# A change to a kernel

A Trainium2 kernel in raw Bass. Each change is traced through the code before it is run; then its result is given, and at the end why.

## The inputs

From the reference program:

~~~python
kernel_name = 'mk_recurrent_d1_jaxref_r8_e1f749'
~~~

The reference program's inputs, by name, type and shape:

~~~text
L0_attn_hidden_states: float32 [4, 256, 512]
L0_attn_in_proj_w: float32 [18560, 512]
L0_attn_conv_w: float32 [10240, 1, 4]
L0_attn_conv_b: float32 [10240]
L0_attn_dt_bias: float32 [128]
L0_attn_D: float32 [128]
L0_attn_norm_w: float32 [8192]
L0_attn_out_proj_w: float32 [512, 8192]
L0_ffn_gate_w: float32 [16, 512]
L0_ffn_u: float32 [896, 512]
L0_ffn_g: float32 [896, 512]
L0_ffn_d: float32 [512, 896]
~~~

## The kernel

This version passes the check below. Parts that the changes do not touch are left out, as marked.

~~~python
from contextlib import ExitStack
import numpy as np
import concourse.bass as bass
from concourse import mybir
ALU = mybir.AluOpType
ACT = mybir.ActivationFunctionType
F32 = mybir.dt.float32
F32R = mybir.dt.float32r
U32 = mybir.dt.uint32
P = 128
T = 1024
H = 512
KT = H // P
NH, HD = 128, 64
G = 8
GH = NH // G
NTT = T // P
NX = 10
NGP = 8
NOP = 8
GROUP_PIECES = NX + NGP + NOP
NE, FI = 16, 56
NF = NE * FI // P
NCP = NX * 5
EPS = 1e-5
STG = 4
WXS = 3
PHASE1 = [[("x", 0, m) for m in range(3, NX)], [("x", 1, m) for m in range(3, NX)]]
GATE_PIECES = [("g", 0, i) for i in range(NGP)]
OUT_PIECES = [("o", 0, i) for i in range(NOP)]
SEQ = []
for _i, _x in enumerate(PHASE1[0]):
    SEQ += [_x, GATE_PIECES[_i]]
SEQ += [GATE_PIECES[7]]
SEQ += OUT_PIECES + [("x", 1, m) for m in range(3)]
SEQ += PHASE1[1]
SEQ += [("x", 2, m) for m in range(3)]
POS = {p: i for i, p in enumerate(SEQ)}
NPIECE = len(SEQ)
assert NPIECE % STG == 0
DTV = 4 + 2 * G
INIT = 12
AHEAD = 3
C_ID, C_TRI, C_NGT, C_A, C_IOTA, C_RC, CW = 0, 128, 512, 640, 768, 784, 784 + 1024
def constants():
    c = np.zeros((P, CW), np.float32)
    i = np.arange(P)
    le = (i[:, None] <= i[None, :]).astype(np.float32)
    c[:, C_ID:C_ID + P] = np.eye(P)
    c[:, C_TRI:C_TRI + 3 * P] = np.concatenate([le, np.ones((P, P)), le], 1)
    c[:, C_NGT:C_NGT + P] = -(i[:, None] > i[None, :]).astype(np.float32)
    c[:, C_A:C_A + NH] = -(np.arange(NH) + 1)
    c[:, C_IOTA:C_IOTA + NE] = np.arange(NE)
    rc = np.zeros((P, 2, 4, P), np.float32)
    for part in range(2):
        for h in range(4):
            rc[2 + 4 * part + h, :, h, :] = -1.0
    c[:, C_RC:C_RC + 1024] = rc.reshape(P, 1024)
    return c
def selector():
    return (np.arange(NE)[:, None] == np.arange(NE * FI)[None, :] // FI).astype(np.float32)
def build(nc, hid, wstream, wdt, cparams, nweight, dtb, dvec, rw, consts, sel, out):
    with ExitStack() as ctx:
        def sb(name, shape, dt=F32):
            return ctx.enter_context(nc.sbuf_tensor(name, shape, dt))
        def psum(name, shape):
            return ctx.enter_context(nc.psum_tensor(name, shape, F32))
        def sem(name):
            return ctx.enter_context(nc.semaphore(name))
        cs_rows = nc.dram_tensor("cs_rows", [2, NTT, NH, P], F32).ap()
        cs_cols = nc.dram_tensor("cs_cols", [4, 2, NH, 3, P], F32).ap()
        dt_scr = nc.dram_tensor("dt_scr", [P, G, 2, P], F32).ap()
# ... lines 73 to 80 left out
        wo_lo = sb("wo_lo", [P, NOP, H], F32R)
        acc = sb("acc", [P, NTT, H])
        xdt = sb("xdt", [P, 4, GH * HD])
        bc = sb("bc", [P, 2, H])
        gm = sb("gm", [P, 2, 3, P])
        decay = sb("decay", [P, 2, 3, 4, P])
        rowt = [sb(f"rowt{i}", [NE, 2, 4, P], F32R) for i in range(2)]
        colt = [sb(f"colt{i}", [10, 3, P], F32R) for i in range(2)]
        conv = sb("conv", [P, 3, H])
        th = sb("th", [P, 2, H])
        xc = sb("xc", [P, 2, H])
        yg = sb("yg", [P, 2, 2, GH * HD])
        yT_hi = sb("yT_hi", [P, NOP, P], F32R)
        yT_lo = sb("yT_lo", [P, NOP, P], F32R)
        cst = sb("cst", [P, C_A])
        dtg = sb("dtg", [P, 2, NTT, GH])
        cpar = sb("cpar", [P, NCP])
        cps = sb("cps", [P, NX, 5])
        nwt = sb("nwt", [P, NOP])
        junk = sb("junk", [P, H], mybir.dt.bfloat16)
        ssq = sb("ssq", [P, 2, 2, 2])
        msq = sb("msq", [P, 2, 2])
        rstd = sb("rstd", [P, 2, 2])
        mhalf = sb("mhalf", [P, NTT])
        st6 = sb("st6", [P, NTT, 6])
        mv2 = sb("mv2", [P, NTT, 2])
        ident_b = sb("ident_b", [P, P], mybir.dt.bfloat16)
        mask_b = sb("mask_b", [P, P], mybir.dt.bfloat16)
        ident = cst[:, C_ID:C_ID + P]
        tri3 = cst[:, C_TRI:C_TRI + 3 * P]
        ngt = cst[:, C_NGT:C_NGT + P]
        pj = [psum(f"pj{i}", [P, H]) for i in range(2)]
        seg = psum("seg", [P, 3, H])
        xbank = [pj[0][:, :], pj[1][:, :], seg[:, 2, :]]
        gbank = [pj[1][:, :], pj[0][:, :]]
        yb = psum("yb", [P, H])
        tb = psum("tb", [P, H])
        ob = psum("ob", [P, H])
        fbank = [[pj[0][:, :], pj[1][:, :]], [seg[:, 0, :], seg[:, 1, :]]]
        tbank = [tb[:, :], yb[:, :], ob[:, :]]
        names = """consts tail pw xn_st xn_v xn_p xn xn_T xT_hi xT_lo wdt_hi wdt_lo pdt dt_raw dt_T z sp_a sp_e sp_l dtv dt_scr cs_p
            cs_hi cs_lo scr init hi lo cpar cps nw dtload pj tap conv tanh silu xt xdt bc_prod gm
            segs exp w y xD u sg yg sq ms rstd yT yhi ylo o acc frl rt_q rt_c rt_p rt_e rt_d rt_x rt_s rt_T
            rt_hi rt_lo selr fp fth fa fhi flo fo fot fr outs xre""".split()
        S = {n: sem("s_" + n) for n in names}
        s_load = [sem(f"s_load{i}") for i in range(STG)]
        s_hid = [sem(f"s_hid{i}") for i in range(NTT)]
        s_rc = [sem(f"s_rc{i}") for i in range(2)]
        def grown(g, half, per, k):
            return g * (2 * per) + (half * per + k)
        def at(g, half, per, k):
            return grown(g, half, per, k) + 1
        def pieces_until(g, p):
            if p[0] == "x" and p[1] == 0 and p[2] < AHEAD:
                return g * NPIECE + (p[2] + 1)
            return g * NPIECE + (AHEAD + POS[p] + 1)
        def piece_source(g, p):
            kind, half, i = p
            if kind == "x":
                return (g + half // 2) * GROUP_PIECES + i
            return g * GROUP_PIECES + (i + (NX if kind == "g" else NX + NGP))
        def piece_dest(p, hi_lo):
            kind, _, i = p
            if kind == "x":
                return (wx_hi, wx_lo)[hi_lo][:, i % WXS].rearrange("p k c -> p (k c)")
            if kind == "g":
                return (wg_hi, wg_lo)[hi_lo][:, i // KT, i % KT, :]
            return (wo_hi, wo_lo)[hi_lo][:, i, :]
        FFN0 = G * GROUP_PIECES
        K0 = AHEAD + G * NPIECE - AHEAD
        FSEQ = [("x", 0, i) for i in range(2 * NF)] + [("o", 0, i) for i in range(NF)] \
            + [("x", 1, i) for i in range(2 * NF)]
        FPOS = {p: i for i, p in enumerate(FSEQ)}
        def f32(ap):
            return ap.bitcast(F32)
        block = ctx.enter_context(nc.Block())
        dA = decay[:, 0].rearrange("p b h l -> p (b h l)")[:, 0:NTT * NH].rearrange("p (t h) -> p t h", t=NTT)
        dtall = xdt[:, 0]
        tmp1 = xdt[:, 1]
# ... lines 160 to 190 left out
        def _(sp):
            for i in range(NTT):
                nc.sync.dma_start(acc[:, i, :], hid[i * P:(i + 1) * P, :]).then_inc(s_hid[i], 16)
                if i == 0:
                    nc.sync.dma_start(cst[:, :], consts[:, 0:C_A]).then_inc(S["consts"], 16)
# ... lines 196 to 210 left out
            sp.wait_ge(S["scr"], 8 * 16)
            sp.wait_ge(S["init"], INIT)
            def load_piece(g, p):
                k = AHEAD + POS[p]
                sp.wait_ge(S["lo"], g * NPIECE + max(k - STG + 1, 1))
                nc.sync.dma_start(stg[:, k % STG, :],
                                  wstream[bass.ds(piece_source(g, p), 1)].rearrange("o p c -> (o p) c")
                                  ).then_inc(s_load[k % STG], 16)
            def load_exponents(g, half, n):
                b, q = n // 4, n % 4
                bb = 2 * half + b
                sp.wait_ge(S["segs"], at(g, half, 8, max(n - 1, 0)))
                h0 = g * GH + 4 * q
                nc.sync.dma_start(f32(rowt[n % 2][0:2]), cs_rows[:, 2 * bb:2 * bb + 2, bass.ds(h0, 4), :]
                                  ).then_inc(s_rc[n % 2], 16)
                for part in range(2):
                    nc.sync.dma_start(f32(colt[n % 2][2 + 4 * part:6 + 4 * part]),
                                      cs_cols[bb, part, bass.ds(h0, 4), :, :]).then_inc(s_rc[n % 2], 16)
            with nc.sync.Fori(0, G) as g:
                for half in range(2):
# ... lines 231 to 233 left out
                    for p in SEQ[lo:hi]:
                        load_piece(g, p)
                        if half == 0 and p == SEQ[3]:
                            sp.wait_ge(S["dt_scr"], 16)
                            sp.wait_ge(S["xD"], at(g, 0, 8, 0))
                            nc.sync.dma_start(dtg[:, :, :, :].rearrange("p a t h -> p (a t h)"),
                                              dt_scr[:, bass.ds(g, 1)].rearrange("p o a x -> p (o a x)")
                                              ).then_inc(S["dtload"], 16)
                    if half == 0:
                        sp.wait_ge(S["ylo"], at(g, 0, 8, 4))
                        nc.sync.dma_start(nwt[:, :], nweight[bass.ds(g, 1)].rearrange("o p c -> (o p) c")
                                          ).then_inc(S["nw"], 16)
# ... lines 246 to 257 left out
            sp.wait_ge(S["y"], at(G, 0, 8, 0))
            nc.sync.dma_start(rw_raw, rw).then_inc(S["frl"], 16)
            nc.sync.dma_start(selraw, sel).then_inc(S["frl"], 16)
            nc.sync.dma_start(iota, consts[:, C_IOTA:C_IOTA + NE]).then_inc(S["frl"], 16)
            sp.wait_ge(S["xD"], at(G, 0, 8, 0))
            for i in range(NTT):
                nc.sync.dma_start(xdt[:, i // 2, (i % 2) * H:(i % 2 + 1) * H], hid[i * P:(i + 1) * P, :]
# ... lines 265 to 270 left out
            for i in range(NTT):
                sp.wait_ge(S["fr"], 3 * (i + 1))
                nc.sync.dma_start(out[i * P:(i + 1) * P, :], acc[:, i, :]).then_inc(S["outs"], 16)
            sp.wait_ge(S["outs"], 16 * NTT)
        @block.tensor
        def _(pe):
            for name in "pj xt bc_prod segs y yT o".split():
                nc.tensor.sem_inc(S[name], 1)
            def product(dst, hi_w, lo_w, hi_x, lo_x, first, last):
                nc.tensor.matmul(dst, hi_w, hi_x, start=first, stop=False)
                nc.tensor.matmul(dst, hi_w, lo_x, start=False, stop=False)
                return nc.tensor.matmul(dst, lo_w, hi_x, start=False, stop=last)
# ... lines 283 to 313 left out
            pe.wait_ge(S["cs_lo"], 3)
            pe.wait_ge(S["init"], INIT)
            def x_chunk(g, half, m):
                pe.wait_ge(S["lo"], pieces_until(g, ("x", half, m)))
                if m < 2:
                    pe.wait_ge(S["sg"], at(g, half, 8, 0))
                elif m == 2:
                    pe.wait_ge(S["exp"], at(g, half, 8, 0))
                else:
                    pe.wait_ge(S["conv"], at(g, half, 3 * NX, 3 * (m - 2)))
# ... lines 324 to 328 left out
            def x_turn(g, half, j):
                pe.wait_ge(S["silu"], at(g, half, NX, j + 3))
                if j == 0:
                    pe.wait_ge(S["u"], at(g, half, 8, 0))
                else:
                    pe.wait_ge(S["xdt"], at(g, half, 8, j))
                for t in range(4):
                    mm = nc.tensor.transpose(yb[:, t * P:(t + 1) * P], xc[:, j % 2, t * P:(t + 1) * P], ident)
                mm.then_inc(S["xt"], 1)
            def bc_products(g, half):
                pe.wait_ge(S["silu"], at(g, half, NX, 2))
                pe.wait_ge(S["exp"], at(g, half, 8, 0))
                for b in range(2):
                    t0 = 2 * b * P
                    nc.tensor.matmul(seg[:, b, 0:2 * P], bc[:, 0, t0:t0 + P], bc[:, 1, t0:t0 + 2 * P],
                                     start=True, stop=True)
                    mm = nc.tensor.matmul(seg[:, b, 2 * P:3 * P], bc[:, 0, t0 + P:t0 + 2 * P],
                                          bc[:, 1, t0 + P:t0 + 2 * P], start=True, stop=True)
                mm.then_inc(S["bc_prod"], 1)
            def exponents(g, half, n):
                if n == 0:
                    pe.wait_ge(S["gm"], at(g, half, 2, 2))
                    pe.wait_ge(S["conv"], at(g, half, 3 * NX, 27))
                pe.wait_ge(S["exp"], at(g, half, 8, n))
                pe.wait_ge(s_rc[n % 2], grown(g, half, 4 * 48, 48 * (n // 2 + 1)))
                for blk in range(3):
                    masked = blk != 1
                    mm = nc.tensor.matmul(seg[:, blk, :], colt[n % 2][:, blk, :],
                                          rowt[n % 2][0:10, min(blk, 1)].rearrange("k h l -> k (h l)"),
                                          start=True, stop=not masked)
                    if masked:
                        mm = nc.tensor.matmul(seg[:, blk, :].rearrange("p (h l) -> p h l", h=4), ident_b[:, :],
                                              mask_b[:, :].unsqueeze(1).to_broadcast([P, 4, P]),
                                              start=False, stop=True)
                mm.then_inc(S["segs"], 1)
            def gate_chunk(g, half, n):
                o, t = (n // 2) % 2, 4 * half + 2 * (n // 4) + n % 2
                if half == 0 and n in (0, 2):
                    pe.wait_ge(S["lo"], pieces_until(g, ("g", 0, 4 * o + 3)))
                if n < 2:
                    pe.wait_ge(S["conv"], at(g, half, 3 * NX, 3 * (8, 10)[n]))
                else:
                    pe.wait_ge(S["sg"], at(g, half, 8, n - 1))
                for k in range(KT):
                    mm = product(gbank[n % 2], xT_hi[:, k, t * P:(t + 1) * P], xT_lo[:, k, t * P:(t + 1) * P],
                                 wg_hi[:, o, k, :], wg_lo[:, o, k, :], k == 0, k == KT - 1)
                mm.then_inc(S["pj"], 1)
            def scan(g, half, n):
                b, q = n // 4, n % 4
                pe.wait_ge(S["w"], at(g, half, 8, n + 1))
                if n == 0:
                    pe.wait_ge(S["xdt"], at(g, half, 8, 8))
                else:
                    pe.wait_ge(S["u"], at(g, half, 8, n))
                for h in range(4):
                    cols = slice((4 * q + h) * HD, (4 * q + h + 1) * HD)
                    o0, o1 = slice(h * HD, (h + 1) * HD), slice(256 + h * HD, 256 + (h + 1) * HD)
                    nc.tensor.matmul(yb[:, o0], decay[:, n % 2, 0, h, :], xdt[:, 2 * b, cols], start=True, stop=True)
                    nc.tensor.matmul(yb[:, o1], decay[:, n % 2, 1, h, :], xdt[:, 2 * b, cols], start=True, stop=False)
                    mm = nc.tensor.matmul(yb[:, o1], decay[:, n % 2, 2, h, :], xdt[:, 2 * b + 1, cols],
                                          start=False, stop=True)
                mm.then_inc(S["y"], 1)
            def y_turn(g, half, b, done, c, r):
                if r == 0 and c == 0:
                    pe.wait_ge(S["yg"], at(g, half, 8, 4 if done else 0))
                pe.wait_ge(S["ylo"], at(g, half, 8, done + 2 * c + r))
                for i in range(4):
                    col = (4 * r + i) * P
                    mm = nc.tensor.transpose(tb[:, i * P:(i + 1) * P], yg[:, b, c, col:col + P], ident)
                mm.then_inc(S["yT"], 1)
            def out_proj(g, half, done, c, ks=range(NOP)):
                if ks[0] == 0:
                    pe.wait_ge(S["ylo"], at(g, half, 8, done + 2 * c + 2))
                    pe.wait_ge(S["acc"], at(g, half, 4, done // 2 + c))
                    if half == 0 and done:
                        pe.wait_ge(S["lo"], pieces_until(g, ("o", 0, 7)))
                for k in ks:
                    mm = product(ob[:, :], yT_hi[:, k, :], yT_lo[:, k, :], wo_hi[:, k, :], wo_lo[:, k, :],
                                 k == 0, k == NOP - 1)
                if ks[-1] == NOP - 1:
                    mm.then_inc(S["o"], 1)
# ... lines 410 to 443 left out
            pe.wait_ge(S["rt_lo"], 1)
            pe.wait_ge(S["exp"], at(G, 0, 8, 0))
            for i in range(2):
                tok = slice(i * H, (i + 1) * H)
                for k in range(KT):
                    mm = product(seg[0:NE, i, :], rwh[:, k, :], rwl[:, k, :], xT_hi[:, k, tok], xT_lo[:, k, tok],
                                 k == 0, k == KT - 1)
                mm.then_inc(S["rt_q"], 1)
            def experts_in(half, f, part):
                i = 2 * f + part
# ... lines 454 to 456 left out
                if e == 0:
                    pe.wait_ge(S["sg"], at(G, 0, 8, 0))
                if e >= 2:
                    pe.wait_ge(S["fa"], 3 * (e - 2) + 1 + part)
# ... lines 461 to 464 left out
            for c in range(2):
                y_turn(G, 0, 1, 0, c, 0)
                if c == 0:
                    pe.wait_ge(S["rt_c"], 2)
                    pe.wait_ge(S["u"], at(G, 0, 8, 0))
                    for i in range(NTT):
                        mm = nc.tensor.transpose(yb[:, i * NE:(i + 1) * NE],
                                                 xc[0:NE, i // 4, (i % 4) * P:(i % 4 + 1) * P], ident[0:NE, 0:NE])
                    mm.then_inc(S["rt_p"], 1)
                    experts_in(0, 0, 0)
                y_turn(G, 0, 1, 0, c, 1)
# ... lines 476 to 478 left out
            def expert_weights():
                pe.wait_ge(S["rt_s"], 1)
                pe.wait_ge(S["exp"], at(G, 0, 8, 0))
                for i in range(NTT):
                    mm = nc.tensor.transpose(seg[0:NE, i // 4, (i % 4) * P:(i % 4 + 1) * P], wr[:, i, :], ident)
                mm.then_inc(S["rt_T"], 1)
                pe.wait_ge(S["rt_hi"], 2)
                pe.wait_ge(S["rt_lo"], 2)
                pe.wait_ge(S["selr"], 1)
            for half in range(2):
# ... lines 489 to 500 left out
                pe.wait_ge(S["flo"], NF * (half + 1))
                pe.wait_ge(S["acc"], at(G, 0, 4, 2))
                if half == 0:
                    pe.wait_ge(S["lo"], K0 + FPOS[("o", 0, NF - 1)] + 1)
# ... lines 505 to 513 left out
        def _(act):
# ... lines 515 to 531 left out
            act.wait_ge(S["sp_a"], 1)
            nc.scalar.activation(tmp2, tmp1, ACT.Exp, scale=-1.0).then_inc(S["sp_e"], 1)
            act.wait_ge(S["sp_e"], 1)
            nc.scalar.activation(tmp1, tmp2, ACT.Ln, bias=1.0).then_inc(S["sp_l"], 1)
# ... lines 536 to 540 left out
            def split_hi(g, p, need_pj=None, need_o=None):
                k = AHEAD + POS[p]
                act.wait_ge(s_load[k % STG], g * (16 * NPIECE // STG) + 16 * (k // STG + 1))
                if need_pj is not None:
                    act.wait_ge(S["pj"], need_pj)
                if need_o is not None:
                    act.wait_ge(S["o"], need_o)
                nc.scalar.activation(piece_dest(p, 0), stg[:, k % STG, :], ACT.Copy).then_inc(S["hi"], 1)
            act.wait_ge(S["dtv"], DTV)
            nc.scalar.dma_start(dt_scr, drg).then_inc(S["dt_scr"], 16)
            act.wait_ge(S["init"], INIT)
            act.wait_ge(S["cs_hi"], 3)
            act.wait_ge(S["scr"], 8 * 16)
            def tap(g, half, m):
                act.wait_ge(S["pj"], at(g, half, 18, m + 1))
                act.wait_ge(S["silu"], at(g, half, NX, max(m - 2, 0)))
                if half == 0 and m == 0:
                    act.wait_ge(S["cps"], g + 1)
                nc.scalar.activation(conv[:, m % 3, :], xbank[m % 3], ACT.Identity,
                                     bias=cps[:, m, 4:5], scale=cps[:, m, 3:4]).then_inc(S["tap"], 1)
            def x_tanh(g, half, m):
                act.wait_ge(S["conv"], at(g, half, 3 * NX, 3 * (m + 1)))
                if m < 2:
                    act.wait_ge(S["yg"], at(g, half, 8, 0))
                else:
                    act.wait_ge(S["silu"], at(g, half, NX, m - 1))
                nc.scalar.activation(th[:, m % 2, :], conv[:, m % 3, :], ACT.Tanh).then_inc(S["tanh"], 1)
            def gate_tanh(g, half, n):
                act.wait_ge(S["pj"], at(g, half, 18, NX + n + 1))
                if n < 2:
                    act.wait_ge(S["silu"], at(g, half, NX, 9 + n))
                else:
                    act.wait_ge(S["yg"], at(g, half, 8, n - 1))
                nc.scalar.activation(th[:, n % 2, :], gbank[n % 2], ACT.Tanh, scale=0.5).then_inc(S["tanh"], 1)
            def decays(g, half, n):
                act.wait_ge(S["segs"], at(g, half, 8, n + 1))
                act.wait_ge(S["y"], at(g, half, 8, max(n - 1, 0)))
                nc.scalar.activation(decay[:, n % 2].rearrange("p b h l -> p (b h l)"),
                                     seg[:, :, :].rearrange("p b c -> p (b c)"), ACT.Exp).then_inc(S["exp"], 1)
            def square(g, half, n):
                b, o, c = n // 4, (n // 2) % 2, n % 2
                act.wait_ge(S["yg"], at(g, half, 8, n + 1))
                act.wait_ge(S["ms"], at(g, half, 4, 2 if b else 0))
                act.wait_ge(S["sq"], at(g, half, 8, n))
                nc.scalar.activation(junk[:, :], yg[:, b, c, o * H:(o + 1) * H], ACT.Square,
                                     accum_out=ssq[:, b, c, o:o + 1]).then_inc(S["sq"], 1)
            def y_hi(g, half, done, c, r):
                act.wait_ge(S["yT"], at(g, half, 8, done + 2 * c + r + 1))
                act.wait_ge(S["o"], at(g, half, 4, done // 2 + c))
                if half == 0 and done == 4:
                    act.wait_ge(S["nw"], 16 * g + 16)
                for i in range(4):
                    k = 4 * r + i
                    ins = nc.scalar.activation(yT_hi[:, k, :], tb[:, i * P:(i + 1) * P], ACT.Copy,
                                               scale=nwt[:, k:k + 1])
                ins.then_inc(S["yhi"], 1)
            with nc.scalar.Fori(0, G) as g:
                for half in range(2):
                    todo = list(SEQ[(0, 26)[half]:(15, 33)[half]])
                    tap(g, half, 0)
                    for m in range(NX):
                        for p in todo[:1]:
                            split_hi(g, p, need_pj=at(g, half, 18, p[2] - WXS + 1 if p[0] == "x" else 0))
# ... lines 604 to 634 left out
                    square(g, half, 7)
            act.wait_ge(S["frl"], 48)
            act.wait_ge(S["sg"], at(G, 0, 8, 0))
            nc.scalar.activation(rwh.rearrange("p k e -> p (k e)"), rw_raw, ACT.Copy).then_inc(S["rt_hi"], 1)
            act.wait_ge(S["xt"], at(G, 0, 8, 0))
            for i in range(2):
                act.wait_ge(S["rt_q"], i + 1)
                nc.scalar.activation(xc[0:NE, i, :], seg[0:NE, i, :], ACT.Copy).then_inc(S["rt_c"], 1)
            y_hi(G, 0, 0, 0, 0)
            y_hi(G, 0, 0, 0, 1)
            act.wait_ge(S["rt_d"], 1)
            nc.scalar.activation(le, le, ACT.Exp).then_inc(S["rt_e"], 1)
            y_hi(G, 0, 0, 1, 0)
            y_hi(G, 0, 0, 1, 1)
            def ffn_split(kind, half, j):
                k = K0 + FPOS[(kind, half, j)]
                act.wait_ge(s_load[k % STG], 16 * (k // STG + 1))
                if kind == "x" and (half or j >= WXS):
                    prev = 2 * NF * half + j - WXS if j >= WXS else 2 * NF - 1
                    act.wait_ge(S["fp"], 3 * (prev // 2) + prev % 2 + 1)
                nc.scalar.activation(piece_dest((kind, 0, j), 0), stg[:, k % STG, :], ACT.Copy).then_inc(S["hi"], 1)
            act.wait_ge(S["yg"], at(G, 0, 8, 0))
            for half in range(2):
                for f in range(NF):
                    e = half * NF + f
                    act.wait_ge(S["fp"], 3 * e + 1)
                    if e >= 1:
                        act.wait_ge(S["fa"], 3 * e)
                    nc.scalar.activation(th[:, 0, :], fbank[e % 2][0], ACT.Tanh, scale=0.5).then_inc(S["fth"], 1)
                    if e == 0:
                        act.wait_ge(S["rt_T"], 1)
                        act.wait_ge(S["o"], at(G, 0, 4, 2))
                        nc.scalar.activation(wT_hi[:, :], seg[0:NE, 0:2, :].rearrange("p b c -> p (b c)"), ACT.Copy
# ... lines 668 to 689 left out
        def _(pool):
# ... lines 691 to 698 left out
            def split_lo(k_value, p, k):
                pool.wait_ge(S["hi"], k_value)
                nc.gpsimd.tensor_tensor(piece_dest(p, 1), stg[:, k % STG, :], f32(piece_dest(p, 0)),
                                        ALU.subtract).then_inc(S["lo"], 1)
            nc.gpsimd.memset(f32(wo_hi[:, 1:, :]), 0.0).then_inc(S["init"], 1)
            nc.gpsimd.memset(f32(wo_lo[:, 1:, :]), 0.0).then_inc(S["init"], 1)
            pool.wait_ge(S["xn_T"], NTT)
            nc.gpsimd.memset(acc[:, :, :], 0.0).then_inc(S["init"], 1)
            for k in range(AHEAD):
                split_lo(k + 1, ("x", 0, k), k)
            pool.wait_ge(S["dtv"], 3)
            pool.wait_ge(S["wdt_lo"], 1)
            nc.gpsimd.memset(yg[:, 1, :, :], 0.0).then_inc(S["init"], 1)
            pool.wait_ge(S["init"], INIT)
            def d_term(g, half, b, o):
                pool.wait_ge(S["xdt"], at(g, half, 8, 8))
                pool.wait_ge(S["yT"], at(g, half, 8, 4 if b else 0))
                pool.wait_ge(S["sq"], at(g, half, 8, 0))
                for c in range(2):
                    src = xdt[:, 2 * b + c, o * H:(o + 1) * H].rearrange("p (h d) -> p h d", d=HD)
                    r = dtg[:, 1, 4 * half + 2 * b + c, 8 * o:8 * o + 8].unsqueeze(2).to_broadcast([P, 8, HD])
                    nc.gpsimd.tensor_tensor(yg[:, b, c, o * H:(o + 1) * H].rearrange("p (h d) -> p h d", d=HD),
                                            src, r, ALU.mult).then_inc(S["xD"], 1)
            def inverse_rms(g, half, b):
                first = b == 1
                pool.wait_ge(S["ms"], at(g, half, 4, 2 if first else 4))
                pool.wait_ge(S["acc"], at(g, half, 4, 0))
                nc.gpsimd.tensor_tensor(rstd[:, b, :], msq[:, b, :], mhalf[:, 0:2], ALU.pow
                                        ).then_inc(S["rstd"], 1)
            with nc.gpsimd.Fori(0, G) as g:
                for half in range(2):
# ... lines 730 to 756 left out
        def _(dve):
            for name in "conv silu xdt gm w u sg yg ms ylo acc".split():
                nc.vector.sem_inc(S[name], 1)
            nc.vector.memset(ssq[:, :, :, :], 0.0).then_inc(S["init"], 1)
            nc.vector.memset(nwt[:, :], 1.0).then_inc(S["init"], 1)
            def tile_stats(i):
                dve.wait_ge(s_hid[i], 16)
                nc.vector.bn_stats(st6[:, i, :], acc[:, i, :]).then_inc(S["xn_st"], 1)
                dve.wait_ge(S["xn_st"], 2 * i + 1)
                nc.vector.bn_aggr(mv2[:, i, :], st6[:, i, :]).then_inc(S["xn_st"], 1)
                dve.wait_ge(S["xn_st"], 2 * i + 2)
                nc.vector.tensor_scalar(mv2[:, i, 1:2], mv2[:, i, 1:2], EPS, None, ALU.add).then_inc(S["xn_v"], 1)
            def tile_normalize(i):
                dve.wait_ge(S["xn_p"], i + 2)
                nc.vector.tensor_scalar(acc[:, i, :], acc[:, i, :], mv2[:, i, 0:1], mv2[:, i, 1:2],
                                        ALU.subtract, ALU.mult).then_inc(S["xn"], 1)
            def tile_lo(i):
                dve.wait_ge(S["xT_hi"], i + 1)
                sl = slice(i * P, (i + 1) * P)
                nc.vector.tensor_tensor(xT_lo[:, :, sl], tbank[i % 3].rearrange("p (k t) -> p k t", k=KT),
                                        f32(xT_hi[:, :, sl]), ALU.subtract).then_inc(S["xT_lo"], 1)
            for i in range(NTT + 3):
                if i < NTT:
                    tile_stats(i)
                if 1 <= i <= NTT:
                    tile_normalize(i - 1)
                if i >= 3:
                    tile_lo(i - 3)
            dve.wait_ge(S["wdt_hi"], 1)
            nc.vector.tensor_tensor(wo_lo[:, 0, :], wdt_raw, f32(wo_hi[:, 0, :]), ALU.subtract
                                    ).then_inc(S["wdt_lo"], 1)
            dve.wait_ge(S["consts"], 16)
            nc.vector.tensor_copy(ident_b[:, :], ident).then_inc(S["init"], 1)
            nc.vector.tensor_scalar(mask_b[:, :], tri3[:, 0:P], 1e9, -1e9, ALU.mult, ALU.add).then_inc(S["init"], 1)
            dve.wait_ge(S["tail"], 64)
            for i in range(2):
                nc.vector.tensor_copy(rowt[i][0:10].rearrange("k c h l -> k (c h l)"), rcr).then_inc(S["init"], 1)
                nc.vector.tensor_scalar(colt[i][:, :, :].rearrange("k c l -> k (c l)"), rcr[:, 0:3 * P], 0.0, 1.0,
                                        ALU.mult, ALU.add).then_inc(S["init"], 1)
            for i in range(2):
                dve.wait_ge(S["dt_T"], i + 1)
                nc.vector.tensor_tensor(dtall[:, 512 * i:512 * i + 512].rearrange("p (t h) -> p t h", t=4),
                                        seg[:, i, :].rearrange("p (t h) -> p t h", t=4),
                                        dtb_t.unsqueeze(1).to_broadcast([P, 4, NH]), ALU.add).then_inc(S["z"], 1)
            dve.wait_ge(S["sp_l"], 1)
            dve.wait_ge(S["z"], 2)
            nc.vector.scalar_tensor_tensor(out=tmp2, in0=dtall, scalar=0.0, in1=tmp1, op0=ALU.max, op1=ALU.add
                                           ).then_inc(S["dtv"], 1)
            dve.wait_ge(S["dtv"], 1)
            nc.vector.tensor_scalar(tmp1, tmp2, 0.001, 100.0, ALU.max, ALU.min).then_inc(S["dtv"], 1)
            dve.wait_ge(S["dtv"], 2)
            nc.vector.tensor_tensor(dA, tmp1.rearrange("p (t h) -> p t h", t=NTT),
                                    extra[:, 0:NH].unsqueeze(1).to_broadcast([P, NTT, NH]), ALU.mult
                                    ).then_inc(S["dtv"], 1)
            for i in range(3):
                dve.wait_ge(S["cs_hi"], i + 1)
                nc.vector.tensor_tensor(cs_lo_t[:, 4 * i:4 * i + 4, :], seg[:, i, :].rearrange("p (t l) -> p t l", t=4),
                                        f32(cs_hi_t[:, 4 * i:4 * i + 4, :]), ALU.subtract).then_inc(S["cs_lo"], 1)
            nc.vector.reciprocal(tmp2, tmp1).then_inc(S["dtv"], 1)
            dve.wait_ge(S["dtv"], 4)
            for gi in range(G):
# ... lines 818 to 820 left out
                nc.vector.tensor_tensor(drg[:, gi, 1, :].rearrange("p (t h) -> p t h", t=NTT),
                                        tmp2.rearrange("p (t h) -> p t h", t=NTT)[:, :, hs],
                                        d_t[:, hs].unsqueeze(1).to_broadcast([P, NTT, GH]),
                                        ALU.mult).then_inc(S["dtv"], 1)
            def conv_taps(g, half, m):
                x = xbank[m % 3].rearrange("p (b t) -> p b t", b=2)
                y = conv[:, m % 3, :].rearrange("p (b t) -> p b t", b=2)
                dve.wait_ge(S["tap"], at(g, half, NX, m + 1))
                for s in (1, 2, 3):
                    if s > 1:
                        dve.wait_ge(S["conv"], at(g, half, 3 * NX, 3 * m + s - 1))
                    nc.vector.scalar_tensor_tensor(out=y[:, :, s:], in0=x[:, :, 0:256 - s],
                                                   scalar=cps[:, m, 3 - s:4 - s], in1=y[:, :, s:],
                                                   op0=ALU.mult, op1=ALU.add).then_inc(S["conv"], 1)
            def x_silu(g, half, m):
                dve.wait_ge(S["tanh"], at(g, half, 18, m + 1))
                dve.wait_ge(S["conv"], at(g, half, 3 * NX, 3 * m + 3))
                if m < 2:
                    dst = bc[:, m, :]
                    dve.wait_ge(S["bc_prod"], at(g, half, 1, 0))
                else:
                    dst = xc[:, m % 2, :]
                    dve.wait_ge(S["xt"], at(g, half, 8, max(m - 3, 0)))
                nc.vector.scalar_tensor_tensor(out=dst, in0=th[:, m % 2, :], scalar=1.0, in1=conv[:, m % 3, :],
                                               op0=ALU.add, op1=ALU.mult).then_inc(S["silu"], 1)
            def x_times_dt(g, half, j):
                dve.wait_ge(S["xt"], at(g, half, 8, j + 1))
                if j == 0:
                    if half == 0:
                        dve.wait_ge(S["dtload"], 16 * g + 16)
                    dve.wait_ge(S["y"], at(g, half, 8, 0))
                    dve.wait_ge(S["xD"], at(g, half, 8, 0))
                dt = dtg[:, 0, 4 * half:4 * half + 4, 2 * j:2 * j + 2].unsqueeze(3).to_broadcast([P, 4, 2, HD])
                nc.vector.tensor_tensor(xdt[:, :, j * P:(j + 1) * P].rearrange("p t (h d) -> p t h d", h=2),
                                        yb[:, :].rearrange("p (t h d) -> p t h d", t=4, h=2), dt, ALU.mult
                                        ).then_inc(S["xdt"], 1)
            def mask_products(g, half, b):
                dve.wait_ge(S["bc_prod"], at(g, half, 1, 1))
                dve.wait_ge(S["w"], at(g, half, 8, 0))
                nc.vector.tensor_tensor(gm[:, b].rearrange("p k l -> p (k l)"), seg[:, b, 0:3 * P], tri3, ALU.mult
                                        ).then_inc(S["gm"], 1)
            def block_weights(g, half, n):
                dve.wait_ge(S["exp"], at(g, half, 8, n + 1))
                if n == 0:
                    dve.wait_ge(S["gm"], at(g, half, 2, 2))
                d = decay[:, n % 2]
                nc.vector.tensor_tensor(d, d, gm[:, n // 4].unsqueeze(2).to_broadcast([P, 3, 4, P]), ALU.mult
                                        ).then_inc(S["w"], 1)
            def gate_silu(g, half, n):
                dve.wait_ge(S["tanh"], at(g, half, 18, NX + n + 1))
                nc.vector.scalar_tensor_tensor(out=th[:, n % 2, :], in0=th[:, n % 2, :], scalar=1.0,
                                               in1=gbank[n % 2], op0=ALU.add, op1=ALU.mult
                                               ).then_inc(S["sg"], 1)
            def add_scan(g, half, n):
                b, q = n // 4, n % 4
                dve.wait_ge(S["y"], at(g, half, 8, n + 1))
                dve.wait_ge(S["xD"], at(g, half, 8, 4 * b + 2 * (q // 2) + 2))
                dst = yg[:, b, :, q * 256:(q + 1) * 256]
                nc.vector.tensor_tensor(dst, yb[:, :].rearrange("p (c x) -> p c x", c=2), dst, ALU.add
                                        ).then_inc(S["u"], 1)
            def apply_gate(g, half, n):
                b, o, c = n // 4, (n // 2) % 2, n % 2
                dve.wait_ge(S["u"], at(g, half, 8, (n // 2) * 2 + 2))
                dve.wait_ge(S["sg"], at(g, half, 8, n + 1))
                dst = yg[:, b, c, o * H:(o + 1) * H]
                nc.vector.tensor_tensor(dst, dst, th[:, n % 2, :], ALU.mult).then_inc(S["yg"], 1)
            def mean_square(g, half, b):
                k = 0 if b == 1 else 2
                dve.wait_ge(S["sq"], at(g, half, 8, 0 if b == 1 else 4))
                dve.wait_ge(S["rstd"], at(g, half, 2, 0))
                nc.vector.tensor_tensor(msq[:, b, :], ssq[:, b, :, 0], ssq[:, b, :, 1], ALU.add).then_inc(S["ms"], 1)
                dve.wait_ge(S["ms"], at(g, half, 4, k + 1))
                nc.vector.tensor_scalar(msq[:, b, :], msq[:, b, :], 1.0 / (GH * HD), 4.0 * EPS, ALU.mult, ALU.add
                                        ).then_inc(S["ms"], 1)
            def y_lo(g, half, done, c, r):
                dve.wait_ge(S["yhi"], at(g, half, 8, done + 2 * c + r + 1))
                for i in range(4):
                    k = 4 * r + i
                    ins = nc.vector.scalar_tensor_tensor(out=yT_lo[:, k, :], in0=tb[:, i * P:(i + 1) * P],
                                                         scalar=nwt[:, k:k + 1], in1=f32(yT_hi[:, k, :]),
                                                         op0=ALU.mult, op1=ALU.subtract)
                ins.then_inc(S["ylo"], 1)
            def add_output(g, half, done, c):
                b = 0 if done else 1
                tile = 4 * half + c if done else (6 if half == 0 else 2) + c
                dve.wait_ge(S["o"], at(g, half, 4, done // 2 + c + 1))
                dve.wait_ge(S["rstd"], at(g, half, 2, 2 if done else 1))
                nc.vector.scalar_tensor_tensor(out=acc[:, tile, :], in0=ob[:, :], scalar=rstd[:, b, c:c + 1],
                                               in1=acc[:, tile, :], op0=ALU.mult, op1=ALU.add
                                               ).then_inc(S["acc"], 1)
            with nc.vector.Fori(0, G) as g:
                for half in range(2):
                    if half == 0:
                        dve.wait_ge(S["cpar"], 16 * g + 16)
                        dve.wait_ge(S["tap"], at(g, 0, NX, 0))
                        nc.vector.tensor_scalar(cps[:, :, :].rearrange("p m k -> p (m k)"), cpar[:, :], 0.5, None,
                                                ALU.mult).then_inc(S["cps"], 1)
                        dve.wait_ge(S["cps"], g + 1)
                    for m in range(NX):
# ... lines 920 to 962 left out
            def step(ins):
                steps[0] += 1
                ins.then_inc(S["rt_x"], 1)
                dve.wait_ge(S["rt_x"], steps[0])
            dve.wait_ge(S["frl"], 48)
            nc.vector.tensor_copy(sel_all[:, 0:NE * FI], selraw).then_inc(S["selr"], 1)
            y_lo(G, 0, 0, 0, 0)
            y_lo(G, 0, 0, 0, 1)
            logits = yb[:, 0:NTT * NE].rearrange("p (t e) -> p t e", t=NTT)
            dve.wait_ge(S["rt_p"], 1)
            for i in range(NTT):
                step(nc.vector.max(mx8[:, i, :], logits[:, i, :]))
            nc.vector.tensor_tensor(le, logits, mx8[:, :, 0:1].to_broadcast([P, NTT, NE]), ALU.subtract
                                    ).then_inc(S["rt_d"], 1)
            y_lo(G, 0, 0, 1, 0)
            y_lo(G, 0, 0, 1, 1)
            add_output(G, 0, 0, 0)
            dve.wait_ge(S["rt_e"], 1)
            for i in range(NTT):
                step(nc.vector.max(mx8[:, i, :], le[:, i, :]))
# ... lines 983 to 987 left out
            for i in range(NTT):
                for j, dst in enumerate((wr, wr1)):
                    step(nc.vector.tensor_scalar(dst[:, i, :], iota, ixf[:, i, j:j + 1], w2[:, i, j:j + 1],
                                                 ALU.is_equal, ALU.mult))
            nc.vector.tensor_tensor(wr, wr, wr1, ALU.add).then_inc(S["rt_s"], 1)
            add_output(G, 0, 0, 1)
            dve.wait_ge(S["rt_hi"], 2)
# ... lines 995 to 997 left out
            for half in range(2):
                for f in range(NF):
                    e = half * NF + f
                    dve.wait_ge(S["fth"], e + 1)
                    nc.vector.scalar_tensor_tensor(out=conv[:, 0, :], in0=th[:, 0, :], scalar=1.0, in1=fbank[e % 2][0],
                                                   op0=ALU.add, op1=ALU.mult).then_inc(S["fa"], 1)
                    dve.wait_ge(S["fa"], 3 * e + 1)
                    dve.wait_ge(S["fp"], 3 * e + 3)
                    nc.vector.tensor_tensor(conv[:, 1, :], conv[:, 0, :], fbank[e % 2][1], ALU.mult).then_inc(S["fa"], 1)
                    dve.wait_ge(S["fa"], 3 * e + 2)
                    if e >= 2:
                        dve.wait_ge(S["fhi"], e - 1)
                    nc.vector.scalar_tensor_tensor(out=xc[:, e % 2, :], in0=conv[:, 1, :], scalar=0.5,
                                                   in1=tb[:, :], op0=ALU.mult, op1=ALU.mult).then_inc(S["fa"], 1)
                    dve.wait_ge(S["fhi"], e + 1)
                    nc.vector.tensor_tensor(hT_lo[:, f, :], xc[:, e % 2, :], f32(hT_hi[:, f, :]), ALU.subtract
                                            ).then_inc(S["flo"], 1)
                for t in range(4):
# ... lines 1016 to 1025 left out
                    nc.vector.tensor_tensor(acc[:, i, :], conv[:, 1, :], xdt[:, i // 2, (i % 2) * H:(i % 2 + 1) * H],
                                            ALU.add).then_inc(S["fr"], 1)
def kernel(**inputs):
    import concourse.bacc as bacc
# ... lines 1030 to 1032 left out
    def contraction_tiles(w):
        return w.T.reshape(KT, P, -1).transpose(1, 0, 2).reshape(P, -1)
# ... lines 1035 to 1069 left out
    args = [nc.dram_tensor(k, v.shape, mybir.dt.from_np(v.dtype), kind="ExternalInput").ap()
            for k, v in arrays.items()]
    out = nc.dram_tensor("out", (T, H), F32, kind="ExternalOutput").ap()
# ... lines 1073 to 1076 left out
~~~

## The check

Each version is built for the chip and then run in the instruction-level simulator with its race detector on. The run must end, and the outputs must be finite and agree with the reference within bounds. A version can fail by a data race, a semaphore race, a deadlock, NaN or inf, wrong values, a read of memory that it has not written, or a refusal by the build. The simulator fills memory that was never written with NaN and refuses most reads of bytes that still belong to an earlier tile. The race detector takes semaphore waits and drains, with what follows from them, as order. Queue order serves between TensorE's matmuls and transposes, except in the row-tile case below; on another engine it does not order a compute instruction's write after an earlier compute instruction's read, whatever the distance. It also counts as data races, when nothing orders them, two engines on one PSUM bank and 32-partition quadrant, reads included; two matmuls from different row tiles of one tiling mode into one bank and quadrant; and two Pool instructions in which different Q7 cores both read or both write the same 16 partitions, the cores being counted from each operand's start partition. A wait on an engine's compute instruction covers its earlier compute instructions. Most reads of SBUF or PSUM bytes last written under another tensor's name are refused, padding included.

## Change 1, to the kernel above

~~~diff
--- before.py
+++ after.py
@@ -39,7 +39,7 @@
 NPIECE = len(SEQ)
 assert NPIECE % STG == 0
 DTV = 4 + 2 * G
-INIT = 12
+INIT = 10
 AHEAD = 3
 C_ID, C_TRI, C_NGT, C_A, C_IOTA, C_RC, CW = 0, 128, 512, 640, 768, 784, 784 + 1024
 def constants():
@@ -104,8 +104,6 @@
         mhalf = sb("mhalf", [P, NTT])
         st6 = sb("st6", [P, NTT, 6])
         mv2 = sb("mv2", [P, NTT, 2])
-        ident_b = sb("ident_b", [P, P], mybir.dt.bfloat16)
-        mask_b = sb("mask_b", [P, P], mybir.dt.bfloat16)
         ident = cst[:, C_ID:C_ID + P]
         tri3 = cst[:, C_TRI:C_TRI + 3 * P]
         ngt = cst[:, C_NGT:C_NGT + P]
@@ -352,14 +350,9 @@
                 pe.wait_ge(S["exp"], at(g, half, 8, n))
                 pe.wait_ge(s_rc[n % 2], grown(g, half, 4 * 48, 48 * (n // 2 + 1)))
                 for blk in range(3):
-                    masked = blk != 1
                     mm = nc.tensor.matmul(seg[:, blk, :], colt[n % 2][:, blk, :],
                                           rowt[n % 2][0:10, min(blk, 1)].rearrange("k h l -> k (h l)"),
-                                          start=True, stop=not masked)
-                    if masked:
-                        mm = nc.tensor.matmul(seg[:, blk, :].rearrange("p (h l) -> p h l", h=4), ident_b[:, :],
-                                              mask_b[:, :].unsqueeze(1).to_broadcast([P, 4, P]),
-                                              start=False, stop=True)
+                                          start=True, stop=True)
                 mm.then_inc(S["segs"], 1)
             def gate_chunk(g, half, n):
                 o, t = (n // 2) % 2, 4 * half + 2 * (n // 4) + n % 2
@@ -786,8 +779,6 @@
             nc.vector.tensor_tensor(wo_lo[:, 0, :], wdt_raw, f32(wo_hi[:, 0, :]), ALU.subtract
                                     ).then_inc(S["wdt_lo"], 1)
             dve.wait_ge(S["consts"], 16)
-            nc.vector.tensor_copy(ident_b[:, :], ident).then_inc(S["init"], 1)
-            nc.vector.tensor_scalar(mask_b[:, :], tri3[:, 0:P], 1e9, -1e9, ALU.mult, ALU.add).then_inc(S["init"], 1)
             dve.wait_ge(S["tail"], 64)
             for i in range(2):
                 nc.vector.tensor_copy(rowt[i][0:10].rearrange("k c h l -> k (c h l)"), rcr).then_inc(S["init"], 1)
@@ -864,8 +855,9 @@
                 if n == 0:
                     dve.wait_ge(S["gm"], at(g, half, 2, 2))
                 d = decay[:, n % 2]
-                nc.vector.tensor_tensor(d, d, gm[:, n // 4].unsqueeze(2).to_broadcast([P, 3, 4, P]), ALU.mult
-                                        ).then_inc(S["w"], 1)
+                nc.vector.scalar_tensor_tensor(out=d, in0=d, scalar=1.0,
+                                               in1=gm[:, n // 4].unsqueeze(2).to_broadcast([P, 3, 4, P]),
+                                               op0=ALU.min, op1=ALU.mult).then_inc(S["w"], 1)
             def gate_silu(g, half, n):
                 dve.wait_ge(S["tanh"], at(g, half, 18, NX + n + 1))
                 nc.vector.scalar_tensor_tensor(out=th[:, n % 2, :], in0=th[:, n % 2, :], scalar=1.0,
~~~

### Trace

1. The hunks, in order.
 - `INIT = 12` becomes `INIT = 10`: the target of every wait on `S["init"]`.
 - The allocations `ident_b` and `mask_b` go: two bf16 [128,128] SBUF tensors.
 - `exponents`: the second matmul on blocks 0 and 2 goes, and each block's single matmul has `start=True, stop=True`. It touches the three banks of `seg`, `colt`, `rowt` and `S["segs"]`.
 - DVE setup: two writes with `.then_inc(S["init"], 1)` go, those into `ident_b` and `mask_b`.
 - `block_weights`: `tensor_tensor` (mult) becomes `scalar_tensor_tensor` with `op0=ALU.min`, scalar 1.0, and `op1=ALU.mult`, in place on `decay[:, n % 2]`, with `gm` broadcast as `in1`.

2. The `init` count. Pool increments for `wo_hi`, `wo_lo`, `acc` and `yg[:, 1]`: 4. DVE increments for `ssq` and `nwt`: 2. DVE increments for `ident_b` and `mask_b`: 2. DVE increments for `rowt` and `colt` in `for i in range(2)`: 4. The total was 12, which matches the old constant. With two removed it is 10. Waits on SP, PE, ACT and Pool all ask for the whole total `INIT`, so each is met only after all ten increments. Could another use of the removed names remain? In the printed lines `ident_b` and `mask_b` appear only in the removed places. The count closes at 10 of 10.

3. Ordering that went with the removed writes. `dve.wait_ge(S["consts"], 16)` stays, so DVE's later read of `tri3` in `mask_products` still follows the load. PE read the two constants only in the removed matmuls. `colt` and `rowt` keep their increments in `init`. Nothing loses a wait.

4. The PE groups. For n=0: blk 0 writes `seg[:, 0, :]` with K=10, a full bank of 512 fp32; blk 1 writes bank 1 and blk 2 bank 2. Each is now a complete one-matmul group: `start` clears the bank's bits and overwrites, with nothing left to accumulate. `mm.then_inc(S["segs"], 1)` was on the masking matmul of blk 2 and is now on the main matmul of blk 2. The Trainium skill's page on TensorE says matmuls start and complete in program order, so this increment covers blocks 0 and 1. ACT's `act.wait_ge(S["segs"], at(g, half, 8, n + 1))` therefore still sees three complete banks. SP's reuse of `rowt`/`colt` waits on the same count, and those operands are read by nothing later. For n=3 and n=7 the same sequence holds with `n % 2 = 1`. No race here.

5. What the exponents now hold. `colt` starts at 1.0 everywhere, from `rcr * 0.0 + 1.0`; rows 2 to 9 are loaded from `cs_cols`, rows 0 and 1 stay 1. `rowt` rows 0 and 1 are loaded from `cs_rows`; rows 2+4*part+h hold -1 at head h (`rc[2 + 4 * part + h, :, h, :] = -1.0`). So `seg[s, blk, h, l] = cs_rows[l] - cs_cols[blk, s]`, with high and low parts. On blocks 0 and 2 both sides appear to be the running sum over one 128-token tile, and the mask used to add -1e9 where s > l (`tri3[:, 0:P]` is `le`, so `le*1e9 - 1e9` is 0 at s <= l). The lines that form `cs_cols` are left out, but the mask and the `tri3`/`ngt` constants fit this reading.

6. Sizes without the mask. `c[:, C_A:C_A + NH] = -(np.arange(NH) + 1)` gives A = -1 to -128, and `dA` multiplies dt by `extra[:, 0:NH]`, whose fill is left out but whose constant is this one by name and width. dt is clipped by `tmp1 = min(max(tmp2, 0.001), 100)` after a softplus. So the sum falls with l, and for s > l the exponent is positive: the sum of dt*|A| over l+1..s. At the far corner (l=0, s=127) it is 127*|A|*mean(dt). fp32 exp overflows above about 88.7. For head 128 a mean dt of 88.7/(127*128), about 0.0055, is enough. At the 0.001 floor the value is 16.3 and does not overflow. A softplus of an argument near 0 is 0.69, giving about 11000; even mean dt of 0.02 gives 325. Only a dt at its floor nearly everywhere stays below. The dt bias is not printed, but overflow is expected by g=7, n=7 at the latest, and in much earlier head groups for a dt near 0.7: at head 1 the corner is 127*0.69 = 88, and at head 2 already 175, both within g=0, n=0.

7. What follows from overflow. `decays` runs `nc.scalar.activation(decay..., seg..., ACT.Exp)` over all 3*512 columns, the upper-exponent triangle included. It writes +inf to `decay` there. Before the change those entries were exp(-1e9 + x) = 0. So the first iteration already stores inf in SBUF.

8. Does the later arithmetic remove it? `min(inf, 1.0) = 1.0`, then times `gm`, which `mask_products` has multiplied by `tri3`, so `gm` is 0 at s > l: result 0. At s <= l the exponent is at most 0 apart from rounding, and the clamp changes at most that rounding. Block 1 has exponent at most 0 and is not affected. Thus no NaN from 0*inf, and the final output would be finite and correct. The inf exists only between ACT's write and DVE's minimum. The list of failures, however, counts NaN or inf "on the way", and this is an inf as an instruction's output.

9. The new DVE instruction. Order: it waits `S["exp"]` at n+1 and `gm`, and increments `w`, as before. `in0` and `out` are the same AP, element for element, fp32 in SBUF; both inputs start at partition 0, so the two-input quadrant hazard does not arise. `in1` has three free dims: [128 step, 3], [0, 4], [1, 128], which cannot merge. Does this form take three free dims? The Trainium skill names a three-3-D-pattern layout and says it carries no immediate; it does not say what patterns `scalar_tensor_tensor` with an immediate takes. The other printed uses have at most two free dims (`conv_taps`). A refusal by the build stays possible here and unsettled.

10. Weighing. Semaphore counts, PE groups and ordering close. The arithmetic after the clamp is right. Two risks remain: inf written by the unmasked `ACT.Exp` at s > l, nearly certain given A down to -128, and the three-dim operand of the new instruction, which would be met at the build. The first is grounded in printed numbers, the second in a limit not stated. The forecast is inf on the way at the first `decays` calls; the remaining hope is that only outputs are tested for finiteness.

Verdict before the run: it produces NaN or inf (chance of passing: 33 in 100).

### Result

The version was refused by the build.

~~~text
AssertionError: scalar_tensor_tensor: in1 lowers to [[768, 128], [128, 3], [0, 4], [1, 128]], which has 3 free dimensions of more than one element; the compiler back end takes at most two besides the partition dimension (contiguous dimensions merge: slice or rearrange the operand so that they do, or issue one scalar_tensor_tensor per outer index) (the compiler back end: "ScalarTensorTensor instruction requires 2D or 3D inputs")
  line 1065, in kernel: build(nc, *args, out)
  line 749, in build: @block.vector
  line 931, in _: block_weights(g, half, 0)
  line 858, in block_weights: nc.vector.scalar_tensor_tensor(out=d, in0=d, scalar=1.0,
~~~

## Trying a fix

Step 9 left this refusal open. The message's in1 is `gm[:, n // 4]` broadcast: partition pair [768, 128], then three free pairs, [128, 3], [0, 4], [1, 128]; two are allowed. One instruction per block drops the [128, 3]; only the last may increment `w`.

~~~diff
--- before.py
+++ after.py
@@ -855,8 +855,10 @@
                 if n == 0:
                     dve.wait_ge(S["gm"], at(g, half, 2, 2))
-                d = decay[:, n % 2]
-                nc.vector.scalar_tensor_tensor(out=d, in0=d, scalar=1.0,
-                                               in1=gm[:, n // 4].unsqueeze(2).to_broadcast([P, 3, 4, P]),
-                                               op0=ALU.min, op1=ALU.mult).then_inc(S["w"], 1)
+                for blk in range(3):
+                    d = decay[:, n % 2, blk]
+                    ins = nc.vector.scalar_tensor_tensor(out=d, in0=d, scalar=1.0,
+                                                         in1=gm[:, n // 4, blk].unsqueeze(1).to_broadcast([P, 4, P]),
+                                                         op0=ALU.min, op1=ALU.mult)
+                ins.then_inc(S["w"], 1)
             def gate_silu(g, half, n):
                 dve.wait_ge(S["tanh"], at(g, half, 18, NX + n + 1))
~~~

Each `in1` now has the free pairs [0, 4] and [1, 128], within the limit. The three instructions touch disjoint blocks, and a wait on the last covers the earlier two, so `w` still counts one per `n`. The hidden risk is step 8's: the unmasked `ACT.Exp` likely writes inf above the diagonal. The minimum turns it into 1 and `gm` into 0, so the outputs stay finite; a check of intermediate values would still refuse it. Chance of passing: 68 in 100.

The patched version produced NaN or inf.

~~~text
NonfiniteError: dt.float32@seg_set:[[1536, 128], [1, 1536]]_acted has 43557 nonfinite elements, 22.15423583984375%
~~~

### A second try, on top of the first

The first patch removed the refusal; the inf that it hid, step 8's, now shows. The message names an activation over `seg`, 128 by 1536: the `ACT.Exp` of `decays`. Its 43557 nonfinite elements fit inside the two masked triangles, 2*4*128*127/2 = 65024 entries. Removing the `mask_b` matmuls set it off: at s > l the exponent is positive and passes about 88.7, so Exp overflows before DVE's minimum runs. A repair has to bound the exponent before Exp, without the mask. ACT can do so alone: Relu with scale -1 gives max(-x, 0), and Exp with scale -1 then gives exp(min(x, 0)). The second reads what the first wrote, so it needs a semaphore; bounding `seg` on DVE would add handoffs between engines.

~~~diff
--- before.py
+++ after.py
@@ -119,5 +119,5 @@
         names = """consts tail pw xn_st xn_v xn_p xn xn_T xT_hi xT_lo wdt_hi wdt_lo pdt dt_raw dt_T z sp_a sp_e sp_l dtv dt_scr cs_p
             cs_hi cs_lo scr init hi lo cpar cps nw dtload pj tap conv tanh silu xt xdt bc_prod gm
-            segs exp w y xD u sg yg sq ms rstd yT yhi ylo o acc frl rt_q rt_c rt_p rt_e rt_d rt_x rt_s rt_T
+            segs bounded exp w y xD u sg yg sq ms rstd yT yhi ylo o acc frl rt_q rt_c rt_p rt_e rt_d rt_x rt_s rt_T
             rt_hi rt_lo selr fp fth fa fhi flo fo fot fr outs xre""".split()
         S = {n: sem("s_" + n) for n in names}
@@ -569,6 +569,9 @@
                 act.wait_ge(S["segs"], at(g, half, 8, n + 1))
                 act.wait_ge(S["y"], at(g, half, 8, max(n - 1, 0)))
-                nc.scalar.activation(decay[:, n % 2].rearrange("p b h l -> p (b h l)"),
-                                     seg[:, :, :].rearrange("p b c -> p (b c)"), ACT.Exp).then_inc(S["exp"], 1)
+                d = decay[:, n % 2].rearrange("p b h l -> p (b h l)")
+                nc.scalar.activation(d, seg[:, :, :].rearrange("p b c -> p (b c)"), ACT.Relu,
+                                     scale=-1.0).then_inc(S["bounded"], 1)
+                act.wait_ge(S["bounded"], at(g, half, 8, n))
+                nc.scalar.activation(d, d, ACT.Exp, scale=-1.0).then_inc(S["exp"], 1)
             def square(g, half, n):
                 b, o, c = n // 4, (n // 2) % 2, n % 2
~~~

Exp now yields at most 1, and `gm` still zeroes s > l. `bounded` starts at 0, so after the Relu of step `n` it stands at `grown(g, half, 8, n) + 1`, which is `at(g, half, 8, n)`. `exp` is raised by the later instruction, so PE's rewrite of `seg` follows both. The `segs` and `y` waits now guard the Relu. Remaining risks are one more semaphore, likely affordable, and uses of these names in left-out lines. Chance of passing: 87 in 100.

The patched version passed the check.

The run confirms that the operand limit is met and that no inf is left at `ACT.Exp`; the patched version was not run on a chip. Both faults are cured, with the masking matmuls still gone. By step 8's arithmetic the inf would not have reached the outputs, so the second patch serves the check of the activation's output. The cost per step is one more ScalarE instruction with its wait, and three DVE instructions in `block_weights` where there was one; `bounded` is one semaphore in all. Since Exp now yields at most 1, `ALU.min` has no work left. Block 1 is bounded too, though its exponent needs it at most for rounding, if `cs_rows` and `cs_cols`, which are formed in left-out lines, hold what step 5 takes them to hold.

## Why change 1 failed

The refusal rests on the build's rule for `scalar_tensor_tensor`: at most two free dimensions of more than one element after merging. The old `tensor_tensor` took the same broadcast operand and built.

The second fault has its own rule: the simulator refuses an inf in an activation's output, even if a later instruction would remove it. Before the change, the masking matmuls added -1e9 at s > l, ahead of `ACT.Exp`.

On a chip. The build refuses this version, so no program exists and nothing reaches a chip.

The trace in hindsight. Step 9 met the right operand, wrote that its free dims "cannot merge", and left the refusal "possible here and unsettled". Step 10 then ranked it below the overflow, although a build refusal comes before any instruction runs. The shape can be read from the printed code; the limit is a rule of the builder, and the other `scalar_tensor_tensor` uses only hinted at it.

Steps 6, 7 and 10 foretold the overflow. The first try's run bears that out, but does not say at which head or step it began, so the estimates from a dt bias that is not printed stay estimates. Step 6 is too strong in saying that only a dt at its floor nearly everywhere stays below: by its own figure any mean dt under about 0.0055 does, over five times the floor.

Step 8 quotes the check as counting NaN or inf "on the way". Those words are not in it, but the run shows that the reading was right: an activation's result was refused before the outputs were compared. The `init` recount of 10 stands.

To carry over. For a `scalar_tensor_tensor`, such as one that replaces a `tensor_tensor`, write each operand as [step, count] pairs, merge contiguous dimensions, and count those of more than one element left besides the partition: this build refuses more than two. A middle broadcast step of 0 prevents merging. When a mask ahead of an exponential goes and the exponent can then overflow, bound the exponent before it: a clamp behind it comes too late for the check of the activation's output.
